# Non-local attention block with max-pooled keys and values plus residual

A Trainium2 kernel in raw Bass, and a series of changes to it. Each change is traced through the code, then its result is given.

The kernel walks 64 image halves: two opening steps, a hardware loop of 29 turns with two steps each, and four closing steps, all written separately for five engine queues. Each fp32 operand is split into a high and a low float32r part, and the tensor engine forms three products per pair; the output projection is a seven-product Strassen-style scheme over blocks. The scalar engine makes the high parts and the exponentials, the Pool and vector engines make the low parts, and the vector engine also pools, transposes the probabilities and adds results onto the residual tiles that the sync engine loads and stores. Eight PSUM banks are shared: scores, keys and `o_y` use banks 2 and 3, attention, `o_v` and the queries of half 1 use banks 4 and 5, values and `o_x` use banks 6 and 7. Counting semaphores order every handover, and `keep_busy` matmuls on a zeroed `still` buffer only keep the tensor engine active.

## The inputs

The reference program's inputs, by name, type and shape:

~~~text
x: float32 [32, 1024, 32, 32]
L0_conv_theta_w: float32 [256, 1024]
L0_conv_theta_b: float32 [256]
L0_conv_phi_w: float32 [256, 1024]
L0_conv_phi_b: float32 [256]
L0_conv_g_w: float32 [256, 1024]
L0_conv_g_b: float32 [256]
L0_conv_z_w: float32 [1024, 256]
L0_conv_z_b: float32 [1024]
~~~

## The kernel

This version passes the check below.

~~~python
import concourse.bass as bass
from concourse import mybir
from contextlib import ExitStack
P = 128
Q = 32
IMAGES = 32
C = 1024
D = 256
SIDE = 32
N = SIDE * SIDE
M = N // 4
KT = C // P
DT = D // P
MT = M // P
H = N // 2
MH = M // 2
NT = H // P
HALVES = 2 * IMAGES
PERIOD = 2
FIRST = 2
TAIL = 4
TURNS = (HALVES - FIRST - TAIL) // PERIOD
CH = 4
KC = KT // CH
XB = 4
XS = 4
SCALE = float(D) ** -0.5
PIECES = 4
WP = KT * D // PIECES
THETA, PHI, G = range(3)
TH_B, PH_B, G_B, Z_B = 0, DT, 2 * DT, 3 * DT
NB = 3 * DT + KT
HI, LO = 0, 1
PRODUCTS = ((HI, HI), (HI, LO), (LO, HI))
HB = H // 2
TB = KT // 2
A11, A12, S4, A22N, S1, S2, S3 = range(7)
B11, B21, T3, B22, T1, T2, T4 = range(7)
B12 = T3
SPLITS = ((B11, T3), (T1, T4 + 1), (T3, T1))
P1, P2, P6, P5, P7, P3, P4 = range(7)
A_TOP, U_TOP, C11, V_BOT, C22, C12, C21 = range(7)
SUMS = 14
def non_local_block(nc, x, theta_wt, phi_wt, g_wt, z_wt, biases, out):
    f32 = mybir.dt.float32
    f32r = mybir.dt.float32r
    ALU = mybir.AluOpType
    ACT = mybir.ActivationFunctionType
    AX = mybir.AxisListType
    x_v = x.rearrange("b (k p) (j n) -> b j p k n", p=P, j=2)
    out_v = out.rearrange("b (k p) (j n) -> b j p k n", p=P, j=2)
    weights_dram = [w.rearrange("(c k p) d -> c p k d", c=PIECES, p=P) for w in (theta_wt, phi_wt, g_wt)]
    z_dram = z_wt.rearrange("(t p) (c n) -> c t p n", p=P, n=WP)
    with ExitStack() as ctx:
        def sb(name, shape, dt):
            return ctx.enter_context(nc.sbuf_tensor(name, shape, dt))
        def sem(name):
            return ctx.enter_context(nc.semaphore(name))
        theta = [sb(f"theta_{s}", [P, KT, D], f32r) for s in ("hi", "lo")]
        phi = [sb(f"phi_{s}", [P, KT, D], f32r) for s in ("hi", "lo")]
        gw = [sb(f"g_{s}", [P, KT, D], f32r) for s in ("hi", "lo")]
        weights = [theta, phi, gw]
        zw = [sb(f"z_{s}", [P, 7, TB * P], f32r) for s in ("hi", "lo")]
        bias = sb("bias", [P, NB], f32)
        phi_bias = sb("phi_bias", [P, DT], f32)
        xb = [sb(f"x{i}", [P, KC, H], f32) for i in range(XB)]
        xs = [[sb(f"x_split_{s}{i}", [P, KC, H], f32r) for s in ("hi", "lo")] for i in range(XS)]
        x_top = [sb(f"x_top{i}", [P, TB, H], f32) for i in range(2)]
        x_bot = sb("x_bot", [P, TB, H], f32)
        pooled = sb("pooled", [P, KT, MH], f32)
        xp = [sb(f"xp_{s}", [P, KT, M], f32r) for s in ("hi", "lo")]
        q = [sb(f"q_{s}", [P, DT, H], f32r) for s in ("hi", "lo")]
        k = [sb(f"k_{s}", [P, DT, M], f32r) for s in ("hi", "lo")]
        vt = [sb(f"vt_{s}", [P, MT, D], f32r) for s in ("hi", "lo")]
        probs = sb("probs", [P, NT, M], f32)
        negmax = sb("negmax", [P, NT], f32)
        rowsum = sb("rowsum", [P, NT], f32)
        rowinv = sb("rowinv", [P, NT], f32)
        pt_raw = sb("pt_raw", [P, MT, H], f32)
        pt = [sb(f"pt_{s}", [P, MT, H], f32r) for s in ("hi", "lo")]
        att_f = sb("att_f", [P, 8, HB], f32)
        att = [sb(f"att_{s}", [P, 7, HB], f32r) for s in ("hi", "lo")]
        still = sb("still", [P, 256], mybir.dt.bfloat16)
        bank = [ctx.enter_context(nc.psum_tensor(f"bank{i}", [P, 512], f32)) for i in range(8)]
        q_bank = bank[0:2]
        s_bank = bank[2:4]
        a_bank = bank[4:6]
        k_bank, v_bank = bank[2], bank[6]
        o_y, o_v, o_x = bank[2:4], bank[4:6], bank[6:8]
        w_loaded = [[sem(f"w_loaded{i}{p}") for p in range(PIECES)] for i in range(len(weights))]
        z_loaded = [sem(f"z_loaded{p}") for p in range(PIECES)]
        bias_loaded = sem("bias_loaded")
        x_loaded = [sem(f"x_loaded{i}") for i in range(XB)]
        top_loaded = [[sem(f"top_loaded{i}{j}") for j in range(2)] for i in range(2)]
        bot_loaded = [sem(f"bot_loaded{j}") for j in range(2)]
        top_stored = [sem(f"top_stored{i}") for i in range(2)]
        bot_stored = [sem(f"bot_stored{j}") for j in range(2)]
        top_ready = sem("top_ready")
        bot_ready = sem("bot_ready")
        w_hi = sem("w_hi")
        w_ready = sem("w_ready")
        z_sum = sem("z_sum")
        z_hi = sem("z_hi")
        z_ready = sem("z_ready")
        phi_bias_ready = sem("phi_bias_ready")
        still_ready = sem("still_ready")
        x_hi = sem("x_hi")
        x_ready = sem("x_ready")
        x_used = sem("x_used")
        pooled_done = sem("pooled_done")
        xp_hi = sem("xp_hi")
        xp_ready = sem("xp_ready")
        q_done = sem("q_done")
        q_hi = sem("q_hi")
        q_ready = sem("q_ready")
        k_done = sem("k_done")
        k_hi = sem("k_hi")
        k_ready = sem("k_ready")
        v_done = sem("v_done")
        v_hi = sem("v_hi")
        v_ready = sem("v_ready")
        s_done = sem("s_done")
        max_ready = sem("max_ready")
        exp_done = sem("exp_done")
        inv_done = sem("inv_done")
        p_ready = sem("p_ready")
        pt_raw_done = sem("pt_raw_done")
        pt_hi = sem("pt_hi")
        pt_ready = sem("pt_ready")
        a_done = sem("a_done")
        att_copied = sem("att_copied")
        t_done = sem("t_done")
        att_hi = sem("att_hi")
        att_ready = sem("att_ready")
        o_done = sem("o_done")
        o_added = sem("o_added")
        def raw(t):
            return t.bitcast(f32)
        def flat(t):
            return t[:, :, :].rearrange("p a b -> p (a b)")
        def piece(i, p, part):
            return flat(weights[i][part])[:, p * WP:(p + 1) * WP]
        def staged(i, p):
            if i == PHI:
                return flat((probs, att_f)[p // 2])[:, p % 2 * WP:(p % 2 + 1) * WP]
            return (x_top[0] if i == THETA else x_top[1])[:, p, :]
        def z_sums(i):
            return flat(att_f)[:, i * WP:(i + 1) * WP]
        def steps(eng, step):
            step(0, 0)
            step(0, 1)
            with eng.Fori(0, TURNS) as turn:
                for s in range(FIRST, FIRST + PERIOD):
                    step(turn, s)
            for s in range(FIRST, FIRST + TAIL):
                step(TURNS, s)
        def exists(turn, s, ahead):
            return not isinstance(turn, int) or PERIOD * turn + s + ahead < HALVES
        def begun(turn, s, least):
            return not isinstance(turn, int) or PERIOD * turn + s >= least
        def upto(turn, s, each, more):
            return turn * (PERIOD * each) + (s * each + more)
        def image_of(turn, s, more=0):
            return turn * (PERIOD // 2) + (s // 2 + more)
        def chunk_loads(turn, s, c):
            return turn * (PERIOD * CH // XB * 16) + 16 * ((CH * s + c) // XB + 1)
        def q_banks(turn, s):
            return a_bank if isinstance(turn, int) and PERIOD * turn + s == 1 else q_bank
        def x_chunk(s, c):
            return xb[(CH * s + c) % XB]
        def x_split(s, c):
            return xs[(CH * s + c) % XS]
        block = ctx.enter_context(nc.Block())
        @block.sync
        def _(sp):
            def load_x(turn, s, c):
                if begun(turn, s, 1):
                    if isinstance(turn, int):
                        sp.wait_ge(pooled_done, upto(turn, s, CH, c + 1 - XB))
                    sp.wait_ge(x_ready, upto(turn, s, CH, c + 1 - XB))
                sp.dma_start(x_chunk(s, c)[:, :, :], x_v[image_of(turn, s), s % 2, :, c * KC:(c + 1) * KC, :]).then_inc(
                    x_loaded[(CH * s + c) % XB], 16)
            def load_weights(i, p):
                sp.dma_start(staged(i, p).rearrange("p (k d) -> p k d", d=D), weights_dram[i][p]).then_inc(w_loaded[i][p], 16)
            def load_top(turn, s):
                if begun(turn, s, 2):
                    sp.wait_ge(top_stored[s % 2], turn * (PERIOD // 2 * 32) + 32 * (s // 2))
                else:
                    sp.wait_ge(w_ready, ((THETA, G)[s] + 1) * PIECES)
                for j in (1, 0):
                    sp.dma_start(x_top[s % 2][:, 2 * j:2 * j + 2, :], x_v[image_of(turn, s), s % 2, :, 2 * j:2 * j + 2, :]).then_inc(
                        top_loaded[s % 2][j], 16)
            def load_bot(turn, s):
                for j in range(2):
                    if begun(turn, s, 1):
                        sp.wait_ge(bot_stored[j], upto(turn, s, 16, 0))
                    else:
                        sp.wait_ge(z_ready, 7)
                    sp.dma_start(x_bot[:, 2 * j:2 * j + 2, :], x_v[image_of(turn, s), s % 2, :, TB + 2 * j:TB + 2 * j + 2, :]).then_inc(
                        bot_loaded[j], 16)
            def store_top(turn, s):
                for j in range(2):
                    sp.wait_ge(o_added, upto(turn, s, SUMS, 2 * C12 + j + 1))
                    sp.dma_start(out_v[image_of(turn, s), s % 2, :, 2 * j:2 * j + 2, :], x_top[s % 2][:, 2 * j:2 * j + 2, :]).then_inc(
                        top_stored[s % 2], 16)
            def store_bot(turn, s):
                for j in range(2):
                    sp.wait_ge(o_added, upto(turn, s, SUMS, 2 * C21 + j + 1))
                    sp.dma_start(out_v[image_of(turn, s), s % 2, :, TB + 2 * j:TB + 2 * j + 2, :], x_bot[:, 2 * j:2 * j + 2, :]).then_inc(
                        bot_stored[j], 16)
            for c in range(CH):
                load_weights(THETA, c)
                load_x(0, 0, c)
            for p in range(PIECES):
                load_weights(PHI, p)
            load_x(0, 1, 0)
            load_x(0, 1, 1)
            for p in range(PIECES):
                load_weights(G, p)
            load_x(0, 1, 2)
            load_x(0, 1, 3)
            for p in range(PIECES):
                sp.dma_start(x_bot[:, p, :], z_dram[p // 2, p % 2]).then_inc(z_loaded[p], 16)
            for c in range(CH):
                load_x(0, 2, c)
            def step(turn, s):
                load_top(turn, s)
                if begun(turn, s, 1):
                    load_bot(turn, s - 1)
                if exists(turn, s, 3):
                    for c in range(CH - 1):
                        load_x(turn, s + 3, c)
                if begun(turn, s, 1):
                    store_top(turn, s - 1)
                if exists(turn, s, 3):
                    load_x(turn, s + 3, CH - 1)
                if begun(turn, s, 1):
                    store_bot(turn, s - 1)
            steps(sp, step)
            last = FIRST + TAIL - 1
            load_bot(TURNS, last)
            store_top(TURNS, last)
            store_bot(TURNS, last)
            for j in range(2):
                sp.wait_ge(top_stored[j], IMAGES * 32)
                sp.wait_ge(bot_stored[j], HALVES * 16)
        @block.scalar
        def _(act):
            act.dma_start(bias[:, :], biases).then_inc(bias_loaded, 16)
            def hi_weights(i, p):
                act.wait_ge(w_loaded[i][p], 16)
                nc.scalar.activation(piece(i, p, HI), staged(i, p), ACT.Copy,
                                     scale=SCALE if i == PHI else 1.0).then_inc(w_hi, 1)
            def hi_x(turn, s, c):
                act.wait_ge(x_loaded[(CH * s + c) % XB], chunk_loads(turn, s, c))
                if begun(turn, s, 1) or c >= XS:
                    act.wait_ge(x_used, upto(turn, s, CH, c + 1 - XS))
                nc.scalar.activation(flat(x_split(s, c)[HI]), flat(x_chunk(s, c)), ACT.Copy).then_inc(x_hi, 1)
            def hi_pooled(turn, s, source):
                act.wait_ge(pooled_done, upto(turn, s, CH, CH))
                nc.scalar.activation(xp[HI][:, :, (s % 2) * MH:(s % 2 + 1) * MH], source, ACT.Copy).then_inc(xp_hi, 1)
            def hi_q(turn, s):
                for m in range(DT):
                    if m < DT - 1:
                        act.wait_ge(q_done, upto(turn, s, DT - 1, m + 1))
                    else:
                        act.wait_ge(x_used, upto(turn, s, CH, CH))
                    nc.scalar.activation(q[HI][:, m, :], q_banks(turn, s)[m][:, :], ACT.Identity,
                                         bias=bias[:, TH_B + m:TH_B + m + 1]).then_inc(q_hi, 1)
            def hi_k(image):
                act.wait_ge(k_done, image + 1)
                for m in range(DT):
                    nc.scalar.activation(k[HI][:, m, :], k_bank[:, m * M:(m + 1) * M], ACT.Identity,
                                         bias=phi_bias[:, m:m + 1]).then_inc(k_hi, 1)
            def hi_v(image):
                act.wait_ge(v_done, image + 1)
                nc.scalar.activation(flat(vt[HI]), v_bank[:, :], ACT.Copy).then_inc(v_hi, 1)
            def copy_att(turn, s):
                for m in range(DT):
                    act.wait_ge(a_done, upto(turn, s, DT, m + 1))
                    nc.scalar.activation(att_f[:, m:m + 3:2, :], a_bank[m][:, :].rearrange("p (j n) -> p j n", n=HB), ACT.Identity,
                                         bias=bias[:, G_B + m:G_B + m + 1]).then_inc(att_copied, 1)
            def hi_att(turn, s, group):
                if group:
                    act.wait_ge(t_done, upto(turn, s, 4, 2 + group))
                else:
                    act.wait_ge(att_copied, upto(turn, s, DT, DT))
                a, b = SPLITS[group]
                nc.scalar.activation(att[HI][:, a:b, :], att_f[:, a:b, :], ACT.Copy).then_inc(att_hi, 1)
            def add_bias(tile, i):
                return nc.scalar.activation(tile, tile, ACT.Identity, bias=bias[:, Z_B + i:Z_B + i + 1])
            def bias_top(turn, s):
                for j in range(2):
                    act.wait_ge(top_loaded[s % 2][j], turn * (PERIOD // 2 * 16) + 16 * (s // 2 + 1))
                    for i in (2 * j, 2 * j + 1):
                        last = add_bias(x_top[s % 2][:, i, :], i)
                    last.then_inc(top_ready, 1)
            def bias_bot(turn, s):
                for j in range(2):
                    act.wait_ge(bot_loaded[j], upto(turn, s, 16, 16))
                    for i in (2 * j, 2 * j + 1):
                        last = add_bias(x_bot[:, i, :], TB + i)
                    last.then_inc(bot_ready, 1)
            def hi_z(i, source, scale=1.0):
                nc.scalar.activation(zw[HI][:, i, :], source, ACT.Copy, scale=scale).then_inc(z_hi, 1)
            for c in range(CH):
                hi_weights(THETA, c)
                hi_x(0, 0, c)
            for p in range(PIECES):
                hi_weights(PHI, p)
            hi_x(0, 1, 0)
            hi_pooled(0, 0, pooled[:, :, :])
            hi_x(0, 1, 1)
            act.wait_ge(bias_loaded, 16)
            hi_q(0, 0)
            hi_x(0, 1, 2)
            hi_pooled(0, 1, pt_raw[:, :, :].rearrange("p a (b n) -> p (a b) n", n=MH))
            hi_x(0, 1, 3)
            for p in range(PIECES):
                hi_weights(G, p)
            for i, p in ((A11, 0), (A12, 1), (A22N, 3)):
                act.wait_ge(z_loaded[p], 16)
                hi_z(i, x_bot[:, p, :], -1.0 if i == A22N else 1.0)
            hi_x(0, 2, 0)
            for n, i in enumerate((S1, S3, S2, S4)):
                act.wait_ge(z_sum, n + 1)
                hi_z(i, z_sums(n))
            act.wait_ge(phi_bias_ready, 1)
            hi_k(0)
            hi_x(0, 2, 1)
            def exps(turn, s):
                for i in range(NT):
                    if i % 2 == 0:
                        act.wait_ge(max_ready, upto(turn, s, 2, i // 2 + 1))
                    nc.scalar.activation(probs[:, i, :], s_bank[i // 2][:, (i % 2) * M:(i % 2 + 1) * M], ACT.Exp,
                                         bias=negmax[:, i:i + 1], accum_out=rowsum[:, i:i + 1]).then_inc(exp_done, 1)
            def normalize(turn, s):
                act.wait_ge(inv_done, upto(turn, s, 1, 1))
                for i in range(NT):
                    nc.scalar.activation(probs[:, i, :], probs[:, i, :], ACT.Copy, scale=rowinv[:, i:i + 1]).then_inc(p_ready, 1)
            def hi_pt(turn, s):
                act.wait_ge(pt_raw_done, upto(turn, s, P // Q, P // Q))
                nc.scalar.activation(flat(pt[HI]), flat(pt_raw), ACT.Copy).then_inc(pt_hi, 1)
            def step_first(turn, s):
                exps(turn, s)
                normalize(turn, s)
                hi_v(image_of(turn, s))
                hi_x(turn, s + 2, 2)
                hi_q(turn, s + 1)
                bias_top(turn, s)
                hi_pt(turn, s)
                hi_x(turn, s + 2, 3)
                act.wait_ge(z_ready, 7)
                copy_att(turn, s)
                hi_att(turn, s, 0)
                hi_pooled(turn, s + 2, pooled[:, :, :])
            def step_even(turn, s):
                more, next_x = exists(turn, s, 1), exists(turn, s, 2)
                exps(turn, s)
                normalize(turn, s)
                hi_v(image_of(turn, s))
                hi_att(turn, s - 1, 1)
                hi_att(turn, s - 1, 2)
                if next_x:
                    hi_x(turn, s + 2, 0)
                bias_bot(turn, s - 1)
                if next_x:
                    hi_x(turn, s + 2, 1)
                bias_top(turn, s)
                hi_pt(turn, s)
                if next_x:
                    hi_x(turn, s + 2, 2)
                if more:
                    hi_q(turn, s + 1)
                if next_x:
                    hi_x(turn, s + 2, 3)
                    hi_pooled(turn, s + 2, pooled[:, :, :])
                copy_att(turn, s)
                hi_att(turn, s, 0)
            def step_odd(turn, s):
                more, next_x = exists(turn, s, 1), exists(turn, s, 2)
                exps(turn, s)
                hi_att(turn, s - 1, 1)
                normalize(turn, s)
                hi_att(turn, s - 1, 2)
                if next_x:
                    hi_x(turn, s + 2, 0)
                if next_x:
                    hi_x(turn, s + 2, 1)
                bias_bot(turn, s - 1)
                if next_x:
                    hi_pooled(turn, s + 2, pooled[:, :, :])
                    hi_x(turn, s + 2, 2)
                bias_top(turn, s)
                if more:
                    hi_q(turn, s + 1)
                if next_x:
                    hi_x(turn, s + 2, 3)
                hi_pt(turn, s)
                if more:
                    hi_k(image_of(turn, s, 1))
                copy_att(turn, s)
                hi_att(turn, s, 0)
            def step(turn, s):
                if not begun(turn, s, 1):
                    step_first(turn, s)
                else:
                    (step_even, step_odd)[s % 2](turn, s)
            steps(act, step)
            last = FIRST + TAIL - 1
            hi_att(TURNS, last, 1)
            hi_att(TURNS, last, 2)
            bias_bot(TURNS, last)
        @block.gpsimd
        def _(pool):
            def lo_x(turn, s, c):
                pool.wait_ge(x_hi, upto(turn, s, CH, c + 1))
                if begun(turn, s, 3):
                    pool.wait_ge(pooled_done, upto(turn, s, CH, c + 1))
                hi, lo = x_split(s, c)
                nc.gpsimd.tensor_tensor(flat(lo), flat(x_chunk(s, c)), raw(flat(hi)), ALU.subtract).then_inc(x_ready, 1)
            def lo_pooled(turn, s):
                ms = slice((s % 2) * MH, (s % 2 + 1) * MH)
                pool.wait_ge(xp_hi, upto(turn, s, 1, 1))
                nc.gpsimd.tensor_tensor(xp[LO][:, :, ms], pooled[:, :, :], raw(xp[HI][:, :, ms]),
                                        ALU.subtract).then_inc(xp_ready, 1)
            def lo_pt(turn, s):
                pool.wait_ge(pt_hi, upto(turn, s, 1, 1))
                nc.gpsimd.tensor_tensor(flat(pt[LO]), flat(pt_raw), raw(flat(pt[HI])), ALU.subtract).then_inc(pt_ready, 1)
            def difference(t, a, b):
                nc.gpsimd.tensor_tensor(att_f[:, t, :], att_f[:, a, :], att_f[:, b, :], ALU.subtract).then_inc(t_done, 1)
            def lo_att(turn, s, group):
                a, b = SPLITS[group]
                pool.wait_ge(att_hi, upto(turn, s, 3, group + 1))
                nc.gpsimd.tensor_tensor(att[LO][:, a:b, :], att_f[:, a:b, :], raw(att[HI][:, a:b, :]),
                                        ALU.subtract).then_inc(att_ready, 1)
            def blocks(turn, s):
                pool.wait_ge(att_copied, upto(turn, s, DT, DT))
                difference(T1, B12, B11)
                pool.wait_ge(t_done, upto(turn, s, 4, 1))
                difference(T2, B22, T1)
                lo_att(turn, s, 0)
                pool.wait_ge(t_done, upto(turn, s, 4, 2))
                difference(T4, T2, B21)
                difference(T3, B22, B12)
            for c in range(CH):
                lo_x(0, 0, c)
            lo_pooled(0, 0)
            pool.wait_ge(x_ready, CH + 2)
            lo_x(0, 1, 2)
            lo_x(0, 1, 3)
            lo_x(0, 2, 0)
            lo_x(0, 2, 1)
            def step_first(turn, s):
                lo_x(turn, s + 2, 2)
                lo_pt(turn, s)
                lo_x(turn, s + 2, 3)
                blocks(turn, s)
                lo_pooled(turn, s + 2)
            def step(turn, s):
                if not begun(turn, s, 1):
                    return step_first(turn, s)
                next_x = exists(turn, s, 2)
                lo_att(turn, s - 1, 1)
                lo_att(turn, s - 1, 2)
                if next_x:
                    lo_x(turn, s + 2, 0)
                    lo_x(turn, s + 2, 1)
                    if s % 2:
                        lo_pooled(turn, s + 2)
                        lo_x(turn, s + 2, 2)
                        lo_x(turn, s + 2, 3)
                lo_pt(turn, s)
                if next_x and s % 2 == 0:
                    lo_x(turn, s + 2, 2)
                    lo_x(turn, s + 2, 3)
                    lo_pooled(turn, s + 2)
                blocks(turn, s)
            steps(pool, step)
            last = FIRST + TAIL - 1
            lo_att(TURNS, last, 1)
            lo_att(TURNS, last, 2)
        @block.vector
        def _(dve):
            def lo_weights(i, p):
                dve.wait_ge(w_hi, i * PIECES + p + 1)
                nc.vector.scalar_tensor_tensor(out=piece(i, p, LO), in0=staged(i, p),
                                               scalar=SCALE if i == PHI else 1.0, in1=raw(piece(i, p, HI)),
                                               op0=ALU.mult, op1=ALU.subtract).then_inc(w_ready, 1)
            def max_pool(turn, s, c, target):
                dve.wait_ge(x_loaded[(CH * s + c) % XB], chunk_loads(turn, s, c))
                squares = x_chunk(s, c)[:, :, :].rearrange("p k (r two w tow) -> p (k r) w two tow", two=2, tow=2, w=SIDE // 2)
                nc.vector.tensor_reduce(flat(target)[:, c * KC * MH:(c + 1) * KC * MH].rearrange("p (r w) -> p r w", w=SIDE // 2),
                                        squares, AX.XY, ALU.max).then_inc(pooled_done, 1)
            def lo_q(turn, s):
                for m in range(DT):
                    dve.wait_ge(q_hi, upto(turn, s, DT, m + 1))
                    nc.vector.scalar_tensor_tensor(out=q[LO][:, m, :], in0=q_banks(turn, s)[m][:, :],
                                                   scalar=bias[:, TH_B + m:TH_B + m + 1], in1=raw(q[HI][:, m, :]),
                                                   op0=ALU.add, op1=ALU.subtract).then_inc(q_ready, 1)
            def lo_k(image):
                dve.wait_ge(k_hi, image * DT + DT)
                for m in range(DT):
                    nc.vector.scalar_tensor_tensor(out=k[LO][:, m, :], in0=k_bank[:, m * M:(m + 1) * M],
                                                   scalar=phi_bias[:, m:m + 1], in1=raw(k[HI][:, m, :]),
                                                   op0=ALU.add, op1=ALU.subtract).then_inc(k_ready, 1)
            def lo_v(image):
                dve.wait_ge(v_hi, image + 1)
                nc.vector.tensor_tensor(flat(vt[LO]), v_bank[:, :], raw(flat(vt[HI])), ALU.subtract).then_inc(v_ready, 1)
            def transpose_probs(turn, s, b):
                if b == 0:
                    dve.wait_ge(p_ready, upto(turn, s, NT, NT))
                for a in range(P // Q):
                    src = probs[a * Q:(a + 1) * Q, :, :].rearrange("p i (t b m) -> p i t b m", t=MT, m=Q)[:, :, :, b, :]
                    dst = pt_raw[b * Q:(b + 1) * Q, :, :].rearrange("p t (i a n) -> p i t a n", i=NT, n=Q)[:, :, :, a, :]
                    last = nc.vector.transpose(dst, src)
                last.then_inc(pt_raw_done, 1)
            def add(turn, s, which):
                group, source, rows, cols = ((P1, o_x, 0, 0), (P6, o_x, 0, 1), (P2, o_y, 0, 0), (P5, o_v, 1, 1),
                                             (P7, o_x, 1, 1), (P3, o_v, 0, 1), (P4, o_x, 1, 0))[which]
                for j in range(2):
                    dve.wait_ge(o_done, upto(turn, s, SUMS, 2 * group + j + 1))
                    if which == A_TOP:
                        dve.wait_ge(top_ready, upto(turn, s, 2, j + 1))
                    elif which == C11:
                        dve.wait_ge(o_added, upto(turn, s, SUMS, 2 * A_TOP + j + 1))
                    elif which == V_BOT:
                        dve.wait_ge(bot_ready, upto(turn, s, 2, j + 1))
                    elif which == C22:
                        dve.wait_ge(o_added, upto(turn, s, SUMS, 2 * V_BOT + j + 1))
                    tiles = (x_bot if rows else x_top[s % 2])[:, 2 * j:2 * j + 2, cols * HB:(cols + 1) * HB]
                    nc.vector.tensor_tensor(tiles, source[j][:, :].rearrange("p (i n) -> p i n", n=HB), tiles,
                                            ALU.add).then_inc(o_added, 1)
            def sum_z():
                def z_block(p):
                    return x_bot[:, p, :]
                dve.wait_ge(w_ready, (PHI + 1) * PIECES)
                for p in range(PIECES):
                    dve.wait_ge(z_loaded[p], 16)
                nc.vector.tensor_tensor(z_sums(0), z_block(2), z_block(3), ALU.add).then_inc(z_sum, 1)
                nc.vector.tensor_tensor(z_sums(1), z_block(0), z_block(2), ALU.subtract).then_inc(z_sum, 1)
                dve.wait_ge(z_sum, 1)
                nc.vector.tensor_tensor(z_sums(2), z_sums(0), z_block(0), ALU.subtract).then_inc(z_sum, 1)
                dve.wait_ge(z_sum, 3)
                nc.vector.tensor_tensor(z_sums(3), z_block(1), z_sums(2), ALU.subtract).then_inc(z_sum, 1)
            def lo_z(order):
                sources = ((A11, x_bot[:, 0, :], 0), (A12, x_bot[:, 1, :], 1), (S2, z_sums(2), 5), (S1, z_sums(0), 3),
                           (S3, z_sums(1), 4), (S4, z_sums(3), 6), (A22N, x_bot[:, 3, :], 2))
                for n in order:
                    i, source, at = sources[n]
                    dve.wait_ge(z_hi, at + 1)
                    nc.vector.scalar_tensor_tensor(out=zw[LO][:, i, :], in0=source, scalar=-1.0 if i == A22N else 1.0,
                                                   in1=raw(zw[HI][:, i, :]), op0=ALU.mult, op1=ALU.subtract).then_inc(z_ready, 1)
            def lo_x(c):
                dve.wait_ge(x_hi, CH + c + 1)
                dve.wait_ge(x_ready, CH + c)
                hi, lo = x_split(1, c)
                nc.vector.tensor_tensor(flat(lo), flat(x_chunk(1, c)), raw(flat(hi)), ALU.subtract).then_inc(x_ready, 1)
            nc.vector.memset(still[:, :], 0.0).then_inc(still_ready, 1)
            for c in range(CH):
                lo_weights(THETA, c)
                max_pool(0, 0, c, pooled)
            max_pool(0, 1, 0, pt_raw)
            max_pool(0, 1, 1, pt_raw)
            lo_x(0)
            for p in range(PIECES):
                lo_weights(PHI, p)
            lo_x(1)
            max_pool(0, 1, 2, pt_raw)
            max_pool(0, 1, 3, pt_raw)
            dve.wait_ge(xp_hi, 2)
            nc.vector.tensor_tensor(xp[LO][:, :, MH:], pt_raw[:, :, :].rearrange("p a (b n) -> p (a b) n", n=MH),
                                    raw(xp[HI][:, :, MH:]), ALU.subtract).then_inc(xp_ready, 1)
            dve.wait_ge(bias_loaded, 16)
            nc.vector.tensor_scalar(phi_bias[:, :], bias[:, PH_B:PH_B + DT], SCALE, None,
                                    ALU.mult).then_inc(phi_bias_ready, 1)
            lo_q(0, 0)
            sum_z()
            dve.wait_ge(phi_bias_ready, 1)
            lo_k(0)
            for p in range(PIECES):
                lo_weights(G, p)
            def max_scores(turn, s):
                for b in range(2):
                    dve.wait_ge(s_done, upto(turn, s, 2, b + 1))
                    nc.vector.tensor_reduce(negmax[:, 2 * b:2 * b + 2], s_bank[b][:, :].rearrange("p (i m) -> p i m", m=M),
                                            AX.X, ALU.max, negate=True).then_inc(max_ready, 1)
            def invert(turn, s):
                dve.wait_ge(exp_done, upto(turn, s, NT, NT))
                nc.vector.reciprocal(rowinv[:, :], rowsum[:, :]).then_inc(inv_done, 1)
            def pool_ahead(turn, s, c):
                if exists(turn, s, 2):
                    if c == 0:
                        dve.wait_ge(xp_ready, upto(turn, s, 1, 2))
                    max_pool(turn, s + 2, c, pooled)
            def step_first(turn, s):
                max_scores(turn, s)
                lo_z((0, 1, 2))
                invert(turn, s)
                lo_z((3, 4))
                transpose_probs(turn, s, 0)
                transpose_probs(turn, s, 1)
                lo_v(image_of(turn, s))
                lo_q(turn, s + 1)
                transpose_probs(turn, s, 2)
                transpose_probs(turn, s, 3)
                lo_z((5, 6))
                for c in range(CH):
                    pool_ahead(turn, s, c)
            def step_even(turn, s):
                max_scores(turn, s)
                pool_ahead(turn, s, 0)
                invert(turn, s)
                pool_ahead(turn, s, 1)
                lo_v(image_of(turn, s))
                transpose_probs(turn, s, 0)
                transpose_probs(turn, s, 1)
                add(turn, s - 1, A_TOP)
                transpose_probs(turn, s, 2)
                transpose_probs(turn, s, 3)
                add(turn, s - 1, U_TOP)
                add(turn, s - 1, C11)
                pool_ahead(turn, s, 2)
                add(turn, s - 1, V_BOT)
                add(turn, s - 1, C22)
                pool_ahead(turn, s, 3)
                add(turn, s - 1, C12)
                lo_q(turn, s + 1)
                add(turn, s - 1, C21)
            def step_odd(turn, s):
                max_scores(turn, s)
                pool_ahead(turn, s, 0)
                invert(turn, s)
                pool_ahead(turn, s, 1)
                add(turn, s - 1, A_TOP)
                transpose_probs(turn, s, 0)
                pool_ahead(turn, s, 2)
                pool_ahead(turn, s, 3)
                add(turn, s - 1, U_TOP)
                transpose_probs(turn, s, 1)
                add(turn, s - 1, C11)
                add(turn, s - 1, V_BOT)
                transpose_probs(turn, s, 2)
                add(turn, s - 1, C22)
                transpose_probs(turn, s, 3)
                add(turn, s - 1, C12)
                if exists(turn, s, 1):
                    lo_q(turn, s + 1)
                add(turn, s - 1, C21)
                if exists(turn, s, 1):
                    lo_k(image_of(turn, s, 1))
            def step(turn, s):
                if not begun(turn, s, 1):
                    step_first(turn, s)
                else:
                    (step_even, step_odd)[s % 2](turn, s)
            steps(dve, step)
            last = FIRST + TAIL - 1
            for which in range(7):
                add(TURNS, last, which)
        @block.tensor
        def _(pe):
            def product(dst, stationary, moving, start, stop, reopens=False):
                for n, (a, b) in enumerate(PRODUCTS):
                    last = nc.tensor.matmul(dst, stationary(a), moving(b), start=start and n == 0,
                                            stop=stop and n == len(PRODUCTS) - 1, skip_group_check=reopens)
                return last
            def keep_busy(dst, times):
                for _ in range(times):
                    nc.tensor.matmul(dst[:, :256], still[:, :P], still[:, :], start=True, stop=True)
            def project_q(turn, s, c):
                if not exists(turn, s, 0):
                    return
                pe.wait_ge(x_ready, upto(turn, s, CH, c + 1))
                for m in range(DT):
                    for i in range(KC):
                        kt = c * KC + i
                        last = product(q_banks(turn, s)[m][:, :], lambda a: theta[a][:, kt, m * P:(m + 1) * P],
                                       lambda b: x_split(s, c)[b][:, i, :], kt == 0, kt == KT - 1)
                    if c == CH - 1 and m < DT - 1:
                        last.then_inc(q_done, 1)
                last.then_inc(x_used, 1)
            def project_k():
                for m in range(DT):
                    for kt in range(KT):
                        last = product(k_bank[:, m * M:(m + 1) * M], lambda a: phi[a][:, kt, m * P:(m + 1) * P],
                                       lambda b: xp[b][:, kt, :], kt == 0, kt == KT - 1)
                last.then_inc(k_done, 1)
            def project_v():
                for m in range(MT):
                    for kt in range(KT):
                        last = product(v_bank[:, m * D:(m + 1) * D], lambda a: xp[a][:, kt, m * P:(m + 1) * P],
                                       lambda b: gw[b][:, kt, :], kt == 0, kt == KT - 1)
                last.then_inc(v_done, 1)
            def scores(turn, s):
                pe.wait_ge(k_ready, image_of(turn, s, 1) * DT)
                pe.wait_ge(q_ready, upto(turn, s, DT, DT))
                for i in range(NT):
                    for m in range(DT):
                        last = product(s_bank[i // 2][:, (i % 2) * M:(i % 2 + 1) * M],
                                       lambda a: q[a][:, m, i * P:(i + 1) * P], lambda b: k[b][:, m, :],
                                       m == 0, m == DT - 1)
                    if i % 2:
                        last.then_inc(s_done, 1)
            def attend(turn, s):
                pe.wait_ge(v_ready, image_of(turn, s, 1))
                pe.wait_ge(pt_ready, upto(turn, s, 1, 1))
                for m in range(DT):
                    if begun(turn, s, 1):
                        pe.wait_ge(o_added, upto(turn, s - 1, SUMS, 2 * C12 + m + 1))
                    for mt in range(MT):
                        last = product(a_bank[m][:, :], lambda a: vt[a][:, mt, m * P:(m + 1) * P],
                                       lambda b: pt[b][:, mt, :], mt == 0, mt == MT - 1)
                    last.then_inc(a_done, 1)
            def project_out(turn, s, group):
                if not begun(turn, s, 0):
                    return
                zi, bi, banks, opens = ((A11, B11, o_x, True), (A12, B21, o_y, True), (S2, T2, o_x, False),
                                        (S1, T1, o_v, True), (S3, T3, o_x, False), (S4, B22, o_v, False),
                                        (A22N, T4, o_x, False))[group]
                reads = (None, None, A_TOP, None, U_TOP, V_BOT, C22)[group]
                if not begun(turn, s, 1):
                    pe.wait_ge(z_ready, group + 1)
                if group == P1:
                    pe.wait_ge(att_ready, upto(turn, s, 3, 1))
                elif group == P6:
                    pe.wait_ge(att_ready, upto(turn, s, 3, 2))
                elif group == P7:
                    pe.wait_ge(att_ready, upto(turn, s, 3, 3))
                for j in range(2):
                    if reads is not None:
                        pe.wait_ge(o_added, upto(turn, s, SUMS, 2 * reads + j + 1))
                    for i in (2 * j, 2 * j + 1):
                        last = product(banks[j][:, (i % 2) * HB:(i % 2 + 1) * HB], lambda a: zw[a][:, zi, i * P:(i + 1) * P],
                                       lambda b: att[b][:, bi, :], opens and i % 2 == 0, True, True)
                    last.then_inc(o_done, 1)
            pe.wait_ge(still_ready, 1)
            keep_busy(o_x[1], 56)
            for c in range(CH):
                pe.wait_ge(w_ready, THETA * PIECES + c + 1)
                project_q(0, 0, c)
            project_q(0, 1, 0)
            project_q(0, 1, 1)
            keep_busy(o_x[1], 14)
            pe.wait_ge(w_ready, (PHI + 1) * PIECES)
            pe.wait_ge(xp_ready, 2)
            project_k()
            project_q(0, 1, 2)
            keep_busy(o_x[1], 16)
            def step_first(turn, s):
                scores(turn, s)
                pe.wait_ge(w_ready, (G + 1) * PIECES)
                project_v()
                project_q(turn, s + 1, 3)
                project_q(turn, s + 2, 0)
                pe.wait_ge(exp_done, upto(turn, s, NT, NT))
                scores(turn, s + 1)
                project_q(turn, s + 2, 1)
                attend(turn, s)
            def step(turn, s):
                if not begun(turn, s, 1):
                    return step_first(turn, s)
                second = not begun(turn, s, 2)
                if not second:
                    scores(turn, s)
                    pe.wait_ge(o_added, upto(turn, s - 1, SUMS, 0))
                if s % 2 == 0:
                    project_v()
                project_q(turn, s + 1, 2 if second else 0)
                if s % 2 == 0:
                    pe.wait_ge(v_ready, image_of(turn, s, 1))
                project_out(turn, s - 1, P1)
                if not second:
                    project_q(turn, s + 1, 1)
                pe.wait_ge(exp_done, upto(turn, s, NT, NT))
                project_out(turn, s - 1, P2)
                if second:
                    keep_busy(a_bank[0], 32)
                project_out(turn, s - 1, P6)
                project_q(turn, s + 1, 3 if second else 2)
                project_out(turn, s - 1, P5)
                project_out(turn, s - 1, P7)
                if not second:
                    project_q(turn, s + 1, 3)
                ending = not exists(turn, s, 1)
                if ending:
                    keep_busy(q_bank[0], 18)
                project_out(turn, s - 1, P3)
                if ending:
                    keep_busy(q_bank[0], 6)
                project_out(turn, s - 1, P4)
                if ending:
                    keep_busy(q_bank[0], 28)
                if s % 2 and exists(turn, s, 1):
                    pe.wait_ge(xp_ready, upto(turn, s, 1, 3))
                    pe.wait_ge(o_added, upto(turn, s - 1, SUMS, 2 * C11 + 1))
                    project_k()
                attend(turn, s)
            steps(pe, step)
            last = FIRST + TAIL - 1
            keep_busy(q_bank[0], 36)
            pe.wait_ge(o_added, upto(TURNS, last, SUMS, 0))
            for group in range(7):
                project_out(TURNS, last, group)
def kernel(x, L0_conv_theta_w, L0_conv_theta_b, L0_conv_phi_w, L0_conv_phi_b, L0_conv_g_w, L0_conv_g_b,
           L0_conv_z_w, L0_conv_z_b):
    import numpy as np
    import concourse.bacc as bacc
    from concourse.bass_utils import run_bass_kernel_spmd
    def columns(b):
        return np.asarray(b).reshape(-1, P).T
    x = np.asarray(x)
    arrays = {
        "x": np.ascontiguousarray(x.reshape(IMAGES, C, N)),
        "theta_wt": np.ascontiguousarray(np.asarray(L0_conv_theta_w).T),
        "phi_wt": np.ascontiguousarray(np.asarray(L0_conv_phi_w).T),
        "g_wt": np.ascontiguousarray(np.asarray(L0_conv_g_w).T),
        "z_wt": np.ascontiguousarray(np.asarray(L0_conv_z_w).T),
        "biases": np.ascontiguousarray(np.concatenate(
            [columns(L0_conv_theta_b), columns(L0_conv_phi_b), columns(L0_conv_g_b), columns(L0_conv_z_b)], axis=1)),
    }
    nc = bacc.Bacc("TRN2", target_bir_lowering=False, num_devices=1, dynamic_dma_scratch_size=1024)
    f32 = mybir.dt.float32
    args = [nc.dram_tensor(name, a.shape, f32, kind="ExternalInput").ap() for name, a in arrays.items()]
    out = nc.dram_tensor("out", (IMAGES, C, N), f32, kind="ExternalOutput").ap()
    non_local_block(nc, *args, out)
    result = run_bass_kernel_spmd(nc, [arrays], core_ids=[0])
    return result.results[0]["out"].reshape(x.shape)
~~~

## The check

Each version is built for the chip and then run in the instruction-level simulator with its race detector on. The run must end, and the outputs must be finite and agree with the reference within bounds. A version can fail by a data race (a PSUM bank conflict among them), a semaphore race, a deadlock, NaN or inf, wrong values, a read of memory that it has not written, or a refusal by the build. The simulator fills memory that was never written with NaN and refuses most reads of bytes that still belong to an earlier tile.

## Change 1, to the kernel above

~~~diff
--- before.py
+++ after.py
@@ -80,7 +80,7 @@
         pt = [sb(f"pt_{s}", [P, MT, H], f32r) for s in ("hi", "lo")]
         att_f = sb("att_f", [P, 8, HB], f32)
         att = [sb(f"att_{s}", [P, 7, HB], f32r) for s in ("hi", "lo")]
-        still = sb("still", [P, 256], mybir.dt.bfloat16)
+        still = sb("still", [P, 512], mybir.dt.bfloat16)
         bank = [ctx.enter_context(nc.psum_tensor(f"bank{i}", [P, 512], f32)) for i in range(8)]
         q_bank = bank[0:2]
         s_bank = bank[2:4]
@@ -784,7 +784,7 @@
                     project_q(turn, s + 1, 3)
                 ending = not exists(turn, s, 1)
                 if ending:
-                    keep_busy(q_bank[0], 18)
+                    keep_busy(q_bank[0], 36)
                 project_out(turn, s - 1, P3)
                 if ending:
                     keep_busy(q_bank[0], 6)
~~~

The change widens `still` from 256 to 512 columns and doubles one `keep_busy(q_bank[0], ...)` call in the ending step from 18 to 36 matmuls. Two things are to be checked: whether the moving operand `still[:, :]` has the column count of its output `dst[:, :256]`, and whether all SBUF tensors, with `still` at its new size, fit in a partition beside the DMA scratch.

`keep_busy` issues `nc.tensor.matmul(dst[:, :256], still[:, :P], still[:, :], start=True, stop=True)`. With `still` at `[P, 512]` the moving operand has 512 columns and the output names 256, so the two disagree. That call is traced inside the `@block.tensor` body, which is reached only after every `sb(...)` call has returned.

The Trainium skill's SBUF page gives a partition 224 KiB, 229,376 B. `dynamic_dma_scratch_size=1024` takes 1,024 and leaves 228,352. Ahead of `still` stand the three weight pairs (49,152), `zw` (28,672), `xb` (16,384), `xs` (32,768), `x_top` and `x_bot` (24,576), `pooled` (4,096), `xp` (16,384), `q`, `k` and `vt` (16,384), `probs` and `pt_raw` (8,192), `pt` (8,192), `att_f` (8,192), `att` (14,336) and five small tensors (112): 227,440 B.

That leaves at most 912 B, before any padding. 256 bfloat16 columns need 512 B; 512 columns need 1,024 B. The allocation of `still` does not fit, and it is met before the column mismatch.

Verdict: the build refuses it.

Result: the version was refused by the build.

~~~text
AssertionError: ran out of SBUF while allocating tensor still (dt.bfloat16[128, 512]); need 1024B, have 672B (base=228672, top=229344)
  line 826, in kernel: non_local_block(nc, *args, out)
  line 83, in non_local_block: still = sb("still", [P, 512], mybir.dt.bfloat16)
  line 56, in sb: return ctx.enter_context(nc.sbuf_tensor(name, shape, dt))
~~~

## Change 2, to the kernel above

~~~diff
--- before.py
+++ after.py
@@ -80,7 +80,6 @@
         pt = [sb(f"pt_{s}", [P, MT, H], f32r) for s in ("hi", "lo")]
         att_f = sb("att_f", [P, 8, HB], f32)
         att = [sb(f"att_{s}", [P, 7, HB], f32r) for s in ("hi", "lo")]
-        still = sb("still", [P, 256], mybir.dt.bfloat16)
         bank = [ctx.enter_context(nc.psum_tensor(f"bank{i}", [P, 512], f32)) for i in range(8)]
         q_bank = bank[0:2]
         s_bank = bank[2:4]
@@ -103,7 +102,6 @@
         z_hi = sem("z_hi")
         z_ready = sem("z_ready")
         phi_bias_ready = sem("phi_bias_ready")
-        still_ready = sem("still_ready")
         x_hi = sem("x_hi")
         x_ready = sem("x_ready")
         x_used = sem("x_used")
@@ -556,7 +554,6 @@
                 dve.wait_ge(x_ready, CH + c)
                 hi, lo = x_split(1, c)
                 nc.vector.tensor_tensor(flat(lo), flat(x_chunk(1, c)), raw(flat(hi)), ALU.subtract).then_inc(x_ready, 1)
-            nc.vector.memset(still[:, :], 0.0).then_inc(still_ready, 1)
             for c in range(CH):
                 lo_weights(THETA, c)
                 max_pool(0, 0, c, pooled)
@@ -665,9 +662,6 @@
                     last = nc.tensor.matmul(dst, stationary(a), moving(b), start=start and n == 0,
                                             stop=stop and n == len(PRODUCTS) - 1, skip_group_check=reopens)
                 return last
-            def keep_busy(dst, times):
-                for _ in range(times):
-                    nc.tensor.matmul(dst[:, :256], still[:, :P], still[:, :], start=True, stop=True)
             def project_q(turn, s, c):
                 if not exists(turn, s, 0):
                     return
@@ -734,19 +728,15 @@
                         last = product(banks[j][:, (i % 2) * HB:(i % 2 + 1) * HB], lambda a: zw[a][:, zi, i * P:(i + 1) * P],
                                        lambda b: att[b][:, bi, :], opens and i % 2 == 0, True, True)
                     last.then_inc(o_done, 1)
-            pe.wait_ge(still_ready, 1)
-            keep_busy(o_x[1], 56)
             for c in range(CH):
                 pe.wait_ge(w_ready, THETA * PIECES + c + 1)
                 project_q(0, 0, c)
             project_q(0, 1, 0)
             project_q(0, 1, 1)
-            keep_busy(o_x[1], 14)
             pe.wait_ge(w_ready, (PHI + 1) * PIECES)
             pe.wait_ge(xp_ready, 2)
             project_k()
             project_q(0, 1, 2)
-            keep_busy(o_x[1], 16)
             def step_first(turn, s):
                 scores(turn, s)
                 pe.wait_ge(w_ready, (G + 1) * PIECES)
@@ -774,23 +764,14 @@
                     project_q(turn, s + 1, 1)
                 pe.wait_ge(exp_done, upto(turn, s, NT, NT))
                 project_out(turn, s - 1, P2)
-                if second:
-                    keep_busy(a_bank[0], 32)
                 project_out(turn, s - 1, P6)
                 project_q(turn, s + 1, 3 if second else 2)
                 project_out(turn, s - 1, P5)
                 project_out(turn, s - 1, P7)
                 if not second:
                     project_q(turn, s + 1, 3)
-                ending = not exists(turn, s, 1)
-                if ending:
-                    keep_busy(q_bank[0], 18)
                 project_out(turn, s - 1, P3)
-                if ending:
-                    keep_busy(q_bank[0], 6)
                 project_out(turn, s - 1, P4)
-                if ending:
-                    keep_busy(q_bank[0], 28)
                 if s % 2 and exists(turn, s, 1):
                     pe.wait_ge(xp_ready, upto(turn, s, 1, 3))
                     pe.wait_ge(o_added, upto(turn, s - 1, SUMS, 2 * C11 + 1))
@@ -798,7 +779,6 @@
                 attend(turn, s)
             steps(pe, step)
             last = FIRST + TAIL - 1
-            keep_busy(q_bank[0], 36)
             pe.wait_ge(o_added, upto(TURNS, last, SUMS, 0))
             for group in range(7):
                 project_out(TURNS, last, group)
~~~

The change removes `keep_busy` with all its calls, the `still` buffer, its memset and the semaphore `still_ready`. Two things are to be checked: whether every accumulation in `o_x[1]`, `a_bank[0]` and `q_bank[0]` is opened by a `start=True` matmul of its own, and whether the tensor engine's remaining work is ordered against the other engines by semaphore waits alone.

`project_q` passes `kt == 0` as `start`, and `attend` passes `mt == 0`, so each opens its own bank. In `project_out`, `P1` opens `o_x` and `P5` opens `o_v`, which is `a_bank`: the even `i` carries `start=True`. By the Trainium skill's PSUM page that clears the written-bits of the whole bank, so the odd `i` overwrites its 256 columns. None of these sums needs anything that `keep_busy` left.

`still_ready` had one increment and one wait, and both go. The other waits stay. `project_q` awaits `x_ready`, `project_k` follows `w_ready` at 8 and `xp_ready` at 2, and `scores` awaits `k_ready` and `q_ready`. Reuse of banks is held too. Half 1's queries leave banks 4 and 5 before `scores` passes `q_ready` at 4, ahead of `attend` of half 0. Bank 6 is free once `attend` has passed `v_ready` at 1. `P2` overwrites `s_bank` after `exp_done` reaches 8 in step 1. No order rested on the matmuls' duration.

Verdict: it passes the check.

Result: the version passed the check.

## Change 3, to the kernel above

This one passes the check and is taken as given; a later change starts from it.

~~~diff
--- before.py
+++ after.py
@@ -784,7 +784,7 @@
                     project_q(turn, s + 1, 3)
                 ending = not exists(turn, s, 1)
                 if ending:
-                    keep_busy(q_bank[0], 18)
+                    keep_busy(q_bank[0], 36)
                 project_out(turn, s - 1, P3)
                 if ending:
                     keep_busy(q_bank[0], 6)
~~~

## Change 4, on top of change 2

~~~diff
--- before.py
+++ after.py
@@ -211,12 +211,11 @@
                 load_x(0, 0, c)
             for p in range(PIECES):
                 load_weights(PHI, p)
-            load_x(0, 1, 0)
-            load_x(0, 1, 1)
+            for c in range(CH):
+                load_x(0, 1, c)
             for p in range(PIECES):
                 load_weights(G, p)
-            load_x(0, 1, 2)
-            load_x(0, 1, 3)
+            sp.wait_ge(w_ready, (PHI + 1) * PIECES)
             for p in range(PIECES):
                 sp.dma_start(x_bot[:, p, :], z_dram[p // 2, p % 2]).then_inc(z_loaded[p], 16)
             for c in range(CH):
@@ -263,7 +262,7 @@
                         act.wait_ge(q_done, upto(turn, s, DT - 1, m + 1))
                     else:
                         act.wait_ge(x_used, upto(turn, s, CH, CH))
-                    nc.scalar.activation(q[HI][:, m, :], q_banks(turn, s)[m][:, :], ACT.Identity,
+                    nc.scalar.activation(q[HI][:, m, :], q_bank[m][:, :], ACT.Identity,
                                          bias=bias[:, TH_B + m:TH_B + m + 1]).then_inc(q_hi, 1)
             def hi_k(image):
                 act.wait_ge(k_done, image + 1)
@@ -304,6 +303,7 @@
             for c in range(CH):
                 hi_weights(THETA, c)
                 hi_x(0, 0, c)
+            hi_pooled(0, 0, pooled[:, :, :])
             for p in range(PIECES):
                 hi_weights(PHI, p)
             hi_x(0, 1, 0)
~~~

The change reorders the opening loads, holds the `z_dram` loads for `w_ready`, makes `hi_q` always read `q_bank`, and adds an early `hi_pooled(0, 0, ...)`. Two things are to be checked: whether `hi_q` reads the bank that `project_q` fills for each half, half 1 included, and whether the count of `xp_hi` still matches the waits in `lo_pooled` and on the vector engine.

`project_q` of half 1 writes `q_banks(turn, s)`, which is `a_bank` there, and `lo_q` reads the same. `hi_q` now reads `q_bank`, banks 0 and 1, so half 1's high part is taken from other data. That is a fault, but `hi_q(0, 1)` runs in `step_first`, after the scalar engine's whole opening.

The opening now holds `hi_pooled(0, 0, pooled[:, :, :])` twice: the added call, and the older one after `hi_x(0, 1, 0)`. Both write columns 0 to 127 of `xp[HI]`. The first raises `xp_hi` to 1, and this releases the Pool engine's `lo_pooled(0, 0)`, which reads those columns.

The second call waits only for `pooled_done` at 4. Before it, `hi_x(0, 1, 0)` waits for `x_used` at 1, which reaches back to the Pool engine's first `lo_x`; `lo_pooled` is its fifth subtraction. So the second write of `xp[HI]` is unordered against that read: a data race. Its surplus increment also lets the vector engine's wait for `xp_hi` at 2 pass early, but only after this write.

Verdict: it fails with a data race.

Result: the version failed with a data race.

~~~text
RaceCondition: Single-core race (core 0)
WRITE(xp_hi) without proper synchronization with prior op READ(xp_hi) which is Pool instruction #10, but this WRITE is only synchronized with Pool instructions through #6.
Prior Instruction I-972 :  PL TensorTensor wait:S[xp_hi]>=1 out=[dt.float32r@xp_lo_set:[[2048, 128], [256, 8], [1, 128]]] in=[dt.float32@pooled_set:[[1024, 128], [1, 1024]], dt.float32@xp_hi_set:[[2048, 128], [256, 8], [1, 128]]] op=AluOpType.subtract  update:S[xp_ready]++1
Current Instruction I-437 : ACT Activation wait:S[pooled_done]>=4 out=[dt.float32r@xp_hi_set:[[2048, 128], [256, 8], [1, 128]]] in=[dt.float32@pooled_set:[[1024, 128], [1, 1024]], 0, 1, 0] func=ActivationFunctionType.Copy  update:S[xp_hi]++1
~~~

## Change 5, on top of change 3

~~~diff
--- before.py
+++ after.py
@@ -746,7 +746,7 @@
             pe.wait_ge(xp_ready, 2)
             project_k()
             project_q(0, 1, 2)
-            keep_busy(o_x[1], 16)
+            keep_busy(o_x[1], 8)
             def step_first(turn, s):
                 scores(turn, s)
                 pe.wait_ge(w_ready, (G + 1) * PIECES)
~~~

The change halves the `keep_busy(o_x[1], ...)` call between `project_q(0, 1, 2)` and the first step, from 16 to 8 matmuls. Two things are to be checked: whether the first `scores` is held by `k_ready` and `q_ready` rather than by the time these matmuls take, and whether `o_x[1]` holds no live data while they write it.

The first step's `scores(0, 0)` waits for `k_ready` at `image_of(0, 0, 1) * DT` = 2 and `q_ready` at 2. `lo_k(0)` raises `k_ready` twice, after `k_hi` has reached 2, so `hi_k` and `lo_k` have both read `k_bank`, bank 2, and written `k`. `lo_q(0, 0)` raises `q_ready` twice, each after `q_hi`. Bank 2 is also `s_bank[0]`, so these waits guard the operands and the bank that `scores` overwrites. Eight matmuls in front of them instead of 16 change no condition.

`o_x[1]` is `bank[7]`; `v_bank` is `bank[6]`, its neighbour. Bank 7's first real writer is `P1` of half 0 in step 1. Its `i` = 2 matmul has `start=True`, which by the Trainium skill's PSUM page clears the written-bits of the whole bank, and `i` = 3 then overwrites the other 256 columns. The vector engine's `A_TOP` reads bank 7 after `o_done` at 2, which that product raises. The zeros of `keep_busy` come earlier on the same queue and reach no reader.

Verdict: it passes the check.

Result: the version passed the check.

## Change 6, on top of change 2

~~~diff
--- before.py
+++ after.py
@@ -80,6 +80,7 @@
         pt = [sb(f"pt_{s}", [P, MT, H], f32r) for s in ("hi", "lo")]
         att_f = sb("att_f", [P, 8, HB], f32)
         att = [sb(f"att_{s}", [P, 7, HB], f32r) for s in ("hi", "lo")]
+        still = sb("still", [P, 256], mybir.dt.bfloat16)
         bank = [ctx.enter_context(nc.psum_tensor(f"bank{i}", [P, 512], f32)) for i in range(8)]
         q_bank = bank[0:2]
         s_bank = bank[2:4]
@@ -102,6 +103,7 @@
         z_hi = sem("z_hi")
         z_ready = sem("z_ready")
         phi_bias_ready = sem("phi_bias_ready")
+        still_ready = sem("still_ready")
         x_hi = sem("x_hi")
         x_ready = sem("x_ready")
         x_used = sem("x_used")
@@ -554,6 +556,7 @@
                 dve.wait_ge(x_ready, CH + c)
                 hi, lo = x_split(1, c)
                 nc.vector.tensor_tensor(flat(lo), flat(x_chunk(1, c)), raw(flat(hi)), ALU.subtract).then_inc(x_ready, 1)
+            nc.vector.memset(still[:, :], 0.0).then_inc(still_ready, 1)
             for c in range(CH):
                 lo_weights(THETA, c)
                 max_pool(0, 0, c, pooled)
@@ -662,6 +665,9 @@
                     last = nc.tensor.matmul(dst, stationary(a), moving(b), start=start and n == 0,
                                             stop=stop and n == len(PRODUCTS) - 1, skip_group_check=reopens)
                 return last
+            def keep_busy(dst, times):
+                for _ in range(times):
+                    nc.tensor.matmul(dst[:, :256], still[:, :P], still[:, :], start=True, stop=True)
             def project_q(turn, s, c):
                 if not exists(turn, s, 0):
                     return
@@ -731,45 +737,31 @@
             for c in range(CH):
                 pe.wait_ge(w_ready, THETA * PIECES + c + 1)
                 project_q(0, 0, c)
-            project_q(0, 1, 0)
-            project_q(0, 1, 1)
             pe.wait_ge(w_ready, (PHI + 1) * PIECES)
             pe.wait_ge(xp_ready, 2)
             project_k()
-            project_q(0, 1, 2)
-            def step_first(turn, s):
+            pe.wait_ge(w_ready, (G + 1) * PIECES)
+            project_v()
+            def step(turn, s):
                 scores(turn, s)
-                pe.wait_ge(w_ready, (G + 1) * PIECES)
-                project_v()
-                project_q(turn, s + 1, 3)
-                project_q(turn, s + 2, 0)
-                pe.wait_ge(exp_done, upto(turn, s, NT, NT))
-                scores(turn, s + 1)
-                project_q(turn, s + 2, 1)
-                attend(turn, s)
-            def step(turn, s):
-                if not begun(turn, s, 1):
-                    return step_first(turn, s)
-                second = not begun(turn, s, 2)
-                if not second:
-                    scores(turn, s)
+                if begun(turn, s, 2):
                     pe.wait_ge(o_added, upto(turn, s - 1, SUMS, 0))
-                if s % 2 == 0:
+                if s % 2 == 0 and begun(turn, s, 1):
                     project_v()
-                project_q(turn, s + 1, 2 if second else 0)
+                project_q(turn, s + 1, 0)
                 if s % 2 == 0:
                     pe.wait_ge(v_ready, image_of(turn, s, 1))
+                elif not begun(turn, s, 2):
+                    pe.wait_ge(z_ready, 7)
                 project_out(turn, s - 1, P1)
-                if not second:
-                    project_q(turn, s + 1, 1)
+                project_q(turn, s + 1, 1)
                 pe.wait_ge(exp_done, upto(turn, s, NT, NT))
                 project_out(turn, s - 1, P2)
                 project_out(turn, s - 1, P6)
-                project_q(turn, s + 1, 3 if second else 2)
+                project_q(turn, s + 1, 2)
                 project_out(turn, s - 1, P5)
                 project_out(turn, s - 1, P7)
-                if not second:
-                    project_q(turn, s + 1, 3)
+                project_q(turn, s + 1, 3)
                 project_out(turn, s - 1, P3)
                 project_out(turn, s - 1, P4)
                 if s % 2 and exists(turn, s, 1):
~~~

The change restores `still`, its memset and an uncalled `keep_busy`, and replaces the tensor engine's `step_first` and early projections with one uniform step. Two things are to be checked: whether `x_used` can reach what `hi_x(0, 2, 0)` awaits before the tensor engine waits on work behind `hi_k(0)`, and whether `hi_q` and `lo_q` of half 1 read `a_bank` before `attend` overwrites it.

`hi_x(0, 2, 0)` on the scalar engine waits for `x_used` at `upto(0, 2, 4, -3)` = 5. The tensor engine's opening runs `project_q(0, 0, c)` four times, so `x_used` stands at 4. The fifth increment belongs to `project_q(0, 1, 0)`, now inside `step`, behind `project_v()` and `pe.wait_ge(w_ready, (G + 1) * PIECES)`, which asks for 12.

`w_ready` has 8 from `THETA` and `PHI`. The other four come from `lo_weights(G, p)` on the vector engine, behind `lo_k(0)`, which waits for `k_hi` at 2. `hi_k(0)` raises `k_hi`, and on the scalar queue it follows `hi_x(0, 2, 0)`. Scalar waits for tensor, tensor for vector, vector for scalar: deadlock. A second circle lies further on: `project_q(0, 1, 1)` follows the wait for `v_ready` at 1, while `hi_v` follows `hi_x(0, 2, 1)`, which needs `x_used` at 6.

At the second place, `attend` needs `pt_ready`, hence the last transposes, which follow `lo_q` of half 1 on the vector engine's FIFO. That order holds but is never reached.

Verdict: it deadlocks.

Result: the version deadlocked.

~~~text
DeadlockException: Deadlock detected!
simulate(): machine quiescent with 69 timeline(s) still parked — deadlock:
  core 0 I-100: parked on SemWait { wait: SyncWait { sync_type: semaphore, id: 143, ant_name: Some("pooled_done"), wait_mode: sem_ge_imm, wait_value: Some(9), wait_reg: None }, receive_overhead_ns: 0 }
  core 0 I-1300: parked on SemWait { wait: SyncWait { sync_type: semaphore, id: 150, ant_name: Some("k_hi"), wait_mode: sem_ge_imm, wait_value: Some(2), wait_reg: None }, receive_overhead_ns: 7 }
  core 0 I-1301: parked on DeviceAcquire { device: Engine { engine: DVE, component: WAIT_STAGE }, role: OTHER, parts: DeviceParts { mask: 65535, mode: 0 } }
  core 0 I-1303: parked on DeviceAcquire { device: Engine { engine: DVE, component: WAIT_STAGE }, role: OTHER, parts: DeviceParts { mask: 65535, mode: 0 } }
[cut]
~~~
